# A change to a kernel

A Trainium2 kernel in raw Bass for eight cores. Each change is traced through the code before it is run; then its result is given, and at the end why.

## The inputs

From the reference program:

~~~python
kernel_name = 'mk_seq_preln_d1_jaxref_2048_7141a3'
~~~

The reference program's inputs, by name, type and shape, before any split over the cores:

~~~text
L0_attn_x: float32 [1, 16384, 2048]
L0_attn_W: float32 [2048, 2048]
L0_attn_lam_logit: float32 [4]
L0_attn_eta: float32 [4]
L0_attn_gamma: float32 [2048]
L0_attn_beta: float32 [2048]
L0_ffn_SU_ug: float32 [2048]
L0_ffn_SU_dp: float32 [8192]
L0_ffn_Wscale_ug: float32 [16384]
L0_ffn_Wscale_dp: float32 [2048]
L0_ffn_W_up: float32 [8192, 2048]
L0_ffn_W_gate: float32 [8192, 2048]
L0_ffn_W_down: float32 [2048, 8192]
~~~

## The kernel

This version passes the check below. Parts that the changes do not touch are left out, as marked.

~~~python
import numpy as np
import contextlib
import concourse.bass as bass
import concourse.mybir as mybir
from concourse.bass_utils import run_bass_kernel_spmd
F32 = mybir.dt.float32
BF16 = mybir.dt.bfloat16
AF = mybir.ActivationFunctionType
ALU = mybir.AluOpType
NCORE = 8
T = 2048
D = 2048
J = 8192
TC = T // 128
DC = D // 128
JC = J // 128
PREV = (NCORE - 1) * TC
NX = PREV + TC
NB = D // 64
NS = 4 * JC
EPS = 1e-5
SCALE = 64.0
RING = 6
FAR = 5.0e5
WH0 = 8
def tile_order():
    tiles = []
    p = 0
    for i in range(DC):
        tiles += [("W", i), ("P", p)]
        p += 1
    for j in range(TC):
        tiles.append(("O", j))
        for _ in range(6):
            tiles.append(("P", p))
            p += 1
    return tiles
TILES = tile_order()
XTILES = [(k, kind, i) for k, (kind, i) in enumerate(TILES) if kind != "W"]
OWN_AT = [n for n, (_, kind, _) in enumerate(XTILES) if kind == "O"]
PREV_AT = [n for n, (_, kind, _) in enumerate(XTILES) if kind == "P"]
SLOTS = [(0, 0), (0, 1), (1, 0), (1, 1), (0, 2), (1, 2), (0, 3), (1, 3)]
SLOTS += [(jc, g) for jc in range(2, JC) for g in range(4)]
LAST_SLOT = [max(n for n, s in enumerate(SLOTS) if s[0] == jc) for jc in range(JC)]
def build_nc():
    nc = bass.Bass("TRN2", target_bir_lowering=False)
    xfull = nc.dram_tensor("xfull", [PREV * 128, D], F32, kind="ExternalInput")
    xown = nc.dram_tensor("xown", [T, D], F32, kind="ExternalInput")
    wzT = nc.dram_tensor("wzT", [D, D], F32, kind="ExternalInput")
    wug = nc.dram_tensor("wug", [2 * JC, 128, DC * 128], F32, kind="ExternalInput")
    wdn = nc.dram_tensor("wdn", [NB, 128, JC * 64], F32, kind="ExternalInput")
    cpain = nc.dram_tensor("cpain", [128, 10 + PREV], F32, kind="ExternalInput")
    cpbin = nc.dram_tensor("cpbin", [128, 385 + DC + 3 * JC], F32, kind="ExternalInput")
    cpcin = nc.dram_tensor("cpcin", [128, 256], BF16, kind="ExternalInput")
    exin = nc.dram_tensor("exin", [68, T], F32, kind="ExternalInput")
    gammain = nc.dram_tensor("gammain", [1, D], F32, kind="ExternalInput")
    betain = nc.dram_tensor("betain", [1, D], F32, kind="ExternalInput")
    wsdpin = nc.dram_tensor("wsdpin", [1, D], F32, kind="ExternalInput")
    yout = nc.dram_tensor("yout", [T, D], F32, kind="ExternalOutput")
    x2_dram = nc.dram_tensor("x2_dram", [T, D], F32, kind="Internal")
    v_dram = nc.dram_tensor("v_dram", [4, 128, JC, 512], BF16, kind="Internal")
    wdh_dram = nc.dram_tensor("wdh_dram", [NB, 128, JC, 64], BF16, kind="Internal")
    top = contextlib.ExitStack()
    def sem(name):
        return top.enter_context(nc.semaphore(name))
    def sb(name, shape, dt=F32):
        return top.enter_context(nc.sbuf_tensor(name, shape, dt))
    def ps(stack, name, shape, dt=F32):
        return stack.enter_context(nc.psum_tensor(name, shape, dt))
    s_lam = sem("s_lam")
    s_const = sem("s_const")
    s_t = [sem(f"s_t{i}") for i in range(RING)]
    s_gb = sem("s_gb")
    s_x = [sem(f"s_x{i}") for i in range(3)]
    s_x2st = [sem(f"s_x2st{i}") for i in range(3)]
# ... lines 76 to 83 left out
    s_y = [sem(f"s_y{i}") for i in range(8)]
    pe_x = sem("pe_x")
    pe_xt = sem("pe_xt")
    pe_z = sem("pe_z")
# ... lines 88 to 94 left out
    pe_q = sem("pe_q")
    dv_step = sem("dv_step")
    dv_ew = sem("dv_ew")
    dv_set = sem("dv_set")
    dv_bn = sem("dv_bn")
    dv_mv = sem("dv_mv")
    dv_wz = sem("dv_wz")
    dv_pp = sem("dv_pp")
    dv_clm = sem("dv_clm")
    dv_hbn = sem("dv_hbn")
# ... lines 105 to 119 left out
    ac_xb = sem("ac_xb")
    ac_xt = sem("ac_xt")
    ac_z = sem("ac_z")
# ... lines 123 to 131 left out
    gp_rs = sem("gp_rs")
    gp_w4 = sem("gp_w4")
    gp_xb = sem("gp_xb")
    gp_hrs = sem("gp_hrs")
    gp_nb = sem("gp_nb")
    cpc_s = sb("cpc_s", [128, 256], BF16)
    h128_s = cpc_s[:, 0:128]
    i128b_s = cpc_s[:, 128:256]
    lnl = sb("lnl", [128, 5])
    nhalf = sb("nhalf", [128, 2])
    bmat = sb("bmat", [128, 128], BF16)
    amat = sb("amat", [68, T], BF16)
    clpad = sb("clpad", [128, 132], BF16)
    pppad = sb("pppad", [128, DC * 68], BF16)
    ew = sb("ew", [128, 4 * PREV])
    w4b = [sb(f"w4b{i}", [128, 4], BF16) for i in range(8)]
    mv = sb("mv", [128, 2 * NX])
    rs = sb("rs", [128, NX])
    veps = sb("veps", [128, 2])
    bst = [sb(f"bst{i}", [128, 24]) for i in range(3)]
    vscT = sb("vscT", [128, JC])
    wsgT = sb("wsgT", [128, JC])
    suT = sb("suT", [128, DC])
    K = 1024
    arena = nc.sbuf_base
    def at(name, shape, dt, off):
        return nc.alloc_sbuf_tensor_at(name, shape, dt, offset=arena + off)
    wz = at("wz", [128, DC * D], BF16, 0)
    ring = [at(f"ring{i}", [128, D], F32, (64 + 8 * i) * K) for i in range(RING)]
    xb = [at(f"xb{i}", [128, D], BF16, (112 + 4 * i) * K) for i in range(4)]
    z = [at(f"z{j}", [128, D], BF16, (128 + 4 * j) * K) for j in range(TC)]
    xnT = [at(f"xnT{i}", [128, D], BF16, (188 + 4 * i) * K) for i in range(2)]
    ex_s = at("ex_s", [68, T], F32, 128 * K)
# ... lines 165 to 173 left out
    dec = [at(f"dec{k}", [128, 128], F32, (148 + k) * K) for k in range(4)]
    cpa_s = at("cpa_s", [128, 10 + PREV], F32, 152 * K)
    lam_s = cpa_s[:, 0:10]
    expo_s = cpa_s[:, 10:10 + PREV]
    uT_s = at("uT_s", [128, DC * T], BF16, 0)
    xt = [at(f"xt{i}", [128, D], F32, (64 + 8 * i) * K) for i in range(3)]
    hg = at("hg", [128, D], F32, 88 * K)
    xh = [at(f"xh{i}", [128, D], BF16, (96 + 4 * i) * K) for i in range(4)]
    gam_b = at("gam_b", [128, D], F32, 112 * K)
    bet_b = at("bet_b", [128, D], F32, 120 * K)
# ... lines 184 to 200 left out
        pp = ps(st, "pp", [128, 512])
# ... lines 202 to 214 left out
    def hmv(j):
        return mv[:, 2 * j:2 * j + 2]
    def stat(name, j):
        col = 64 + 16 * ("sum", "ssq", "m2", "sqm", "var", "veps", "hrs", "xrs", "nb").index(name) + j
        return mv[:, col:col + 1]
    def wr_mov(i, k):
        return wr[i][:, :].rearrange("p (b c d) -> p b c d", b=8, c=4)[:, :, k, :]
    def wh_product(n, part):
        b, k = (n - 7 - WH0) // 5, (n - 7 - WH0) % 5
        return 8 * b + 2 * k + part if 0 <= b < NB and k < 4 else None
    def ut_done(g, p):
        return (16 * g + 2 * p + 2, 0) if g < 3 else (48 + 2 * (p // 2 + 1), 2 * ((p + 1) // 2))
    def uh_done(g, c):
        return (16 * g + c + 1, 0) if g < 3 else (48 + c // 2 + 1, (c + 1) // 2)
    def pe_program(pe):
        def prev_sums(n):
            i = XTILES[n][2]
            pe.wait_ge(gp_w4, i + 1)
            pe.wait_ge(ac_xb, n + 1)
            for c in range(DC):
                ins = pe.matmul(pp[:, 4 * c:4 * c + 4], xb[n % 4][:, c * 128:(c + 1) * 128],
                                w4b[i % 8][:, :], start=(i == 0 and c == 0),
                                stop=(i == PREV - 1 and c == DC - 1))
            ins.then_inc(pe_x, 1)
        def own_transposes(j, half):
            n = OWN_AT[j]
            pe.wait_ge(ac_xb, n + 1)
            if 2 * j + half:
                pe.wait_ge(ac_xt, 2 * j + half)
            for c in range(8 * half, 8 * half + 8):
                ins = pe.transpose(pt[:, (c % 8) * 128:(c % 8 + 1) * 128],
                                   xb[n % 4][:, c * 128:(c + 1) * 128], i128b_s)
                if half and c == 14:
                    ins.then_inc(pe_x, 1)
            ins.then_inc(pe_xt, 1)
        def own_z(j, first, last):
            for i in range(first, last):
                q, c = i // DC, i % DC
                m = 4 * j + q
                if i == 0:
                    pe.wait_ge(ac_xt, 2 * j + 2)
                    pe.wait_ge(dv_wz, DC)
                if c == 0 and m >= 2:
                    pe.wait_ge(ac_z, m - 1)
                ins = pe.matmul(pz[m % 2][:, :], xnT[j % 2][:, c * 128:(c + 1) * 128],
                                wz[:, c * D + q * 512:c * D + (q + 1) * 512],
                                start=(c == 0), stop=(c == DC - 1))
                if c == DC - 1:
                    ins.then_inc(pe_z, 1)
        def own_state(j, s):
            pe.wait_ge(ac_z, 4 * j + s + 1)
            ins = pe.matmul(pcl[s][0:68, :], clpad[:, 64 - 4 * j:132 - 4 * j],
                            z[j][:, s * 512:(s + 1) * 512], start=(j == 0), stop=(j == TC - 1))
            if s == 3 or j == TC - 1:
                ins.then_inc(pe_cl, 1)
        for n in range(NX):
            kind, i = XTILES[n][1:]
            back = [n - a for a in OWN_AT if a <= n]
            j, d = len(back) - 1, back[-1] if back else None
            if kind == "O":
                if j:
                    own_z(j - 1, 54, 64)
                else:
                    pe.wait_ge(s_const, 16 * 3)
                own_transposes(j, 0)
                continue
            if d == 1:
                own_transposes(j, 1)
            prev_sums(n)
            if d == 1 and j:
                if j == 1:
                    pe.wait_ge(dv_set, 1)
                for s in range(4):
                    own_state(j - 1, s)
            if d is not None and d >= 2:
                own_z(j, 0 if d == 2 else 11 * d - 23, 11 * d - 12)
        own_z(TC - 1, 54, 64)
        pe.wait_ge(dv_pp, 1)
        for s in range(4):
            for c in range(DC):
                pe.matmul(pcl[s][0:68, :], pppad[:, c * 68:(c + 1) * 68],
                          wz[:, c * D + s * 512:c * D + (s + 1) * 512], start=False, stop=False)
            own_state(TC - 1, s)
        def h_half(n):
            j, hh = n // 2, n % 2
            if n < 2:
                pe.wait_ge(dv_clm, 2 * hh + 2)
            if n == 1 or n == 2:
                pe.wait_ge(dv_clm, 4)
            if n >= 3:
                pe.wait_ge(dv_hg, n - 2)
            for s in range(2):
# ... lines 307 to 309 left out
                ins = pe.matmul(ph[n % 3][:, q], amat[:, j * 128:(j + 1) * 128], clm[:, e],
                                start=False, stop=True)
            ins.then_inc(pe_h, 1)
        def u_evacuated(done, sems):
            for want, s in zip(done, sems):
                if want:
                    pe.wait_ge(s, want)
        def u_transposes(g, p):
            pe.wait_ge(ac_xh, 4 * g + 4)
            if p >= 2:
                u_evacuated(ut_done(g, p - 2), (ac_ut, dv_ut))
            elif g:
                u_evacuated(uh_done(g - 1, DC - 2 + p), (ac_uh, dv_uh))
            for c in (2 * p, 2 * p + 1):
                for t in range(4):
                    q = (c % 2) * 512 + t * 128
                    ins = pe.transpose(put[p % 2][:, q:q + 128], xh[t][:, c * 128:(c + 1) * 128],
                                       i128b_s)
            ins.then_inc(pe_ut, 1)
        def u_hadamard(g, c):
            u_evacuated(ut_done(g, max(c // 2, 6 + c if c < 2 else 0)), (ac_ut, dv_ut))
            if c >= 2:
                u_evacuated(uh_done(g, c - 2), (ac_uh, dv_uh))
            u0 = c * T + g * 512
            pe.matmul(puh[c % 2][:, :], h128_s, uT_s[:, u0:u0 + 512],
                      start=True, stop=True).then_inc(pe_uh, 1)
# ... lines 336 to 344 left out
        def wh_matmul(n, part):
            m = wh_product(n, part)
            if m is None:
                return
            b, i = m // 8, m % 8
            pe.wait_ge(dv_wh, b + 1)
            if m >= 2:
                pe.wait_ge(ac_wh, m - 1)
            pe.matmul(pw[part][:, :], h128_s, wbf[b % 2][:, i * 512:(i + 1) * 512],
                      start=True, stop=True).then_inc(pe_wh, 1)
        def beside(n, quarter):
            if n == 2:
                u_transposes(3, 2 * quarter)
                u_transposes(3, 2 * quarter + 1)
            elif n == 3:
                for c in range(4 * quarter, 4 * quarter + 4):
                    u_hadamard(3, c)
            elif quarter % 2:
                wh_matmul(n, quarter // 2)
        def ug_products(out, w, g, n, part, done):
            for c in range(DC):
                ins = pe.matmul(out[:, :], wcb[w][:, c * 128:(c + 1) * 128],
                                uT_s[:, c * T + g * 512:c * T + (g + 1) * 512],
                                start=(c == 0), stop=(c == DC - 1))
                if c == 7:
                    beside(n, 2 * part)
            ins.then_inc(done, 1)
            beside(n, 2 * part + 1)
        for n, (jc, g) in enumerate(SLOTS):
# ... lines 374 to 384 left out
        for grp in range(16):
# ... lines 386 to 392 left out
            for quad in range(16):
# ... lines 394 to 397 left out
                for k in range(4):
                    c = quad * 4 + k
                    for t in range(4):
                        ins = pe.matmul(pd[grp % 2][t][:, :],
                                        vb[tb % 2][:, c * 512 + t * 128:c * 512 + (t + 1) * 128],
                                        wr_mov(n % 8, k), start=(c == 0), stop=(c == JC - 1))
                ins.then_inc(pe_q, 1)
    def dve_program(dv):
        steps = [0]
        def step(ins):
            steps[0] += 1
            ins.then_inc(dv_step, 1)
        def wait_step():
            dv.wait_ge(dv_step, steps[0])
        def weights_of_earlier():
            for k in range(4):
                dv.wait_ge(ac_ew, k + 1)
                e = ew[:, :].rearrange("p (i k) -> p i k", k=4)[:, :, k]
                dv.scalar_tensor_tensor(e, expo_s, FAR, e,
                                        ALU.is_lt, ALU.mult).then_inc(dv_ew, 1)
        def matrices():
            dv.wait_ge(s_const, 16 * 3)
            step(dv.memset(clpad[:, :], 0.0))
            step(dv.memset(pppad[:, :], 0.0))
            dv.wait_ge(ac_ex, 4)
            step(dv.tensor_scalar(bmf[:, :], dec[0][:, :], lam_s[:, 5:6], None, ALU.mult))
            for k in range(1, 4):
                wait_step()
                step(dv.scalar_tensor_tensor(bmf[:, :], dec[k][:, :], lam_s[:, 5 + k:6 + k],
                                             bmf[:, :], ALU.mult, ALU.add))
            wait_step()
            step(dv.tensor_mul(bmf[:, :], bmf[:, :], mge_s))
            wait_step()
            step(dv.tensor_add(bmat[:, :], bmf[:, :], i128f_s))
            for k in range(4):
                dv.wait_ge(ac_ex, 5 + k)
                step(dv.tensor_copy(clpad[:, 64 + k:65 + k], dec[k][:, 0:1]))
            dv.wait_ge(ac_ex, 9)
            step(dv.scalar_tensor_tensor(extmp[:, :], ex_s[:, :], FAR, extmp[:, :],
                                         ALU.is_lt, ALU.mult))
            step(dv.scalar_tensor_tensor(vscT[:, :], wsup_s, SCALE, sudp_s,
                                         ALU.mult, ALU.mult))
            step(dv.tensor_scalar(wsgT[:, :], wsg_s, SCALE, None, ALU.mult))
            step(dv.tensor_scalar(suT[:, :], su_s, 1.0 / (SCALE * float(np.sqrt(D))), None,
                                  ALU.mult))
            wait_step()
            dv.tensor_scalar(amat[:, :], extmp[:, :], lam_s[0:68, 9:10], None,
                             ALU.mult).then_inc(dv_set, 1)
        def aggregate(n):
            dv.wait_ge(dv_bn, n + 1)
            dv.bn_aggr(mv[:, 2 * n:2 * n + 2], bst[n % 3][:, :]).then_inc(dv_mv, 1)
        n = 0
        for k, (kind, i) in enumerate(TILES):
            r = k % RING
            dv.wait_ge(s_t[r], 16 * (k // RING + 1))
            if kind == "W":
                dv.tensor_scalar(wz[:, i * D:(i + 1) * D], ring[r][:, :], -1.0, None,
                                 ALU.mult).then_inc(dv_wz, 1)
                continue
            if n >= 3:
                dv.wait_ge(dv_mv, n - 2)
            for s in range(4):
                ins = dv.bn_stats(bst[n % 3][:, 6 * s:6 * s + 6],
                                  ring[r][:, s * 512:(s + 1) * 512])
            ins.then_inc(dv_bn, 1)
            if n:
                aggregate(n - 1)
            if n == 1:
                weights_of_earlier()
            if n == 10:
                matrices()
            n += 1
        aggregate(NX - 1)
        dv.wait_ge(pe_x, NX)
        dv.tensor_copy(pppad[:, :].rearrange("p (c m) -> p c m", m=68)[:, :, 64:68],
                       pp[:, 0:64].rearrange("p (c k) -> p c k", k=4)).then_inc(dv_pp, 1)
        for s in range(4):
            dv.wait_ge(pe_cl, TC + s)
            dv.tensor_copy(clm[:, s * 512:(s + 1) * 512], pcl[s][0:68, :]).then_inc(dv_clm, 1)
        def u_butterfly(g, k):
            lvl, sub = k // 2, k % 2
            own = uT_s[:, :].rearrange("p (c t) -> p c t", t=T)[:, :, g * 512:(g + 1) * 512]
            tmp = ubf[:, :].rearrange("p (c t) -> p c t", t=512)
            src, dst = (own, tmp) if lvl % 2 == 0 else (tmp, own)
            d = 1 << lvl
            lo, hi = [src.rearrange("p (a two d) t -> p a two d t", two=2, d=d)[:, :, i, :, :]
                      for i in range(2)]
            out = dst.rearrange("p (a two d) t -> p a two d t", two=2, d=d)[:, :, sub, :, :]
# ... lines 486 to 489 left out
            if sub == 0 and (g or k):
                dv.wait_ge(dv_bu, 8 * g + k)
            (dv.tensor_sub if sub else dv.tensor_add)(out, lo, hi).then_inc(dv_bu, 1)
        for j in range(TC):
            for hh in range(2):
                dv.wait_ge(pe_h, 2 * j + hh + 1)
                for s in range(2):
                    i = 2 * hh + s
                    ins = dv.bn_stats(bst[j % 2][:, 6 * i:6 * i + 6],
                                      ph[(2 * j + hh) % 3][:, s * 512:(s + 1) * 512])
            ins.then_inc(dv_hbn, 1)
            dv.wait_ge(dv_hbn, j + 1)
            dv.bn_aggr(hmv(j), bst[j % 2][:, :]).then_inc(dv_hmv, 1)
            if j == 0:
                dv.wait_ge(s_gb, 32)
            dv.wait_ge(dv_hmv, j + 1)
            for hh in range(2):
                half = slice(hh * 1024, (hh + 1) * 1024)
                dv.scalar_tensor_tensor(hg[:, half], ph[(2 * j + hh) % 3][:, :], hmv(j)[:, 0:1],
                                        gam_b[:, half], ALU.subtract, ALU.mult).then_inc(dv_hg, 1)
            dv.wait_ge(gp_hrs, j + 1)
            dv.wait_ge(gp_xb, j + 1)
            dv.wait_ge(dv_hg, 2 * j + 2)
            dv.scalar_tensor_tensor(xt[j % 3][:, :], hg[:, :], stat("hrs", j), xt[j % 3][:, :],
                                    ALU.mult, ALU.add, accum_out=stat("sum", j)).then_inc(dv_x2, 1)
            g, part = (j - 6) // 4, (j - 6) % 4
            if g >= 0 and part < 2:
                for k in range(4 * part, 4 * part + 4):
                    u_butterfly(g, k)
        def halves(buf, dist):
            vv = buf[:, :].rearrange("p (g two q) -> p g two q", two=2, q=dist * 64)
            return vv[:, :, 0, :], vv[:, :, 1, :]
# ... lines 522 to 545 left out
        def v_of(n):
            jc, g = SLOTS[n]
            r = n % 3
            dv.wait_ge(ac_sil, n + 1)
            dv.wait_ge(pe_up, n + 1)
            if jc >= 2 and g == 0:
                dv.wait_ge(s_vst[jc % 2], 16 * (jc // 2))
            dv.scalar_tensor_tensor(vch[jc % 2][:, g * 512:(g + 1) * 512], pu[r][:, :],
                                    vscT[:, jc:jc + 1], silb[n % 2][:, :],
                                    ALU.mult, ALU.mult).then_inc(dv_v, 1)
        for n in range(2):
            v_of(n)
        for p in range(1, 8, 2):
            dv.wait_ge(pe_ut, 24 + p + 1)
            for c in (2 * p, 2 * p + 1):
                dv.tensor_scalar(uT_s[:, c * T + 1536:c * T + 2048],
                                 put[1][:, (c % 2) * 512:(c % 2 + 1) * 512],
                                 suT[:, c:c + 1], None, ALU.mult).then_inc(dv_ut, 1)
        v_of(2)
        for c in range(1, DC, 2):
# ... lines 566 to 594 left out
    def act_program(ac):
        ac.dma_start(out=cpa_s[:, :], in_=cpain[:, :]).then_inc(s_lam, 16)
        ac.dma_start(out=cpc_s[:, :], in_=cpcin[:, :]).then_inc(s_const, 16)
        ac.dma_start(out=cpb_s[:, :], in_=cpbin[:, :]).then_inc(s_const, 16)
        ac.dma_start(out=ex_s[:, :], in_=exin[:, :]).then_inc(s_const, 16)
        ac.wait_ge(gp_lam, 1)
        ac.activation(lnl[:, :], lam_s[:, 0:5], AF.Exp, scale=-1.0).then_inc(ac_lam, 1)
        ac.wait_ge(gp_lam, 2)
        ac.activation(lnl[:, :], lnl[:, :], AF.Ln).then_inc(ac_lam, 1)
        ac.wait_ge(gp_lam, 3)
        for k in range(4):
            ac.activation(ew[:, :].rearrange("p (i k) -> p i k", k=4)[:, :, k], expo_s,
                          AF.Exp, scale=lnl[:, k:k + 1]).then_inc(ac_ew, 1)
        def matrices():
            ac.wait_ge(s_const, 16 * 3)
            for k in range(4):
                ac.activation(dec[k][:, :], td_s, AF.Exp,
                              scale=lnl[:, k:k + 1]).then_inc(ac_ex, 1)
            ac.wait_ge(dv_step, 6)
            for k in range(4):
                ac.activation(dec[k][:, 0:1], rend_s, AF.Exp,
                              scale=lnl[:, k:k + 1]).then_inc(ac_ex, 1)
            ac.activation(extmp[:, :], ex_s[:, :], AF.Exp, scale=lnl[0:68, 4:5]).then_inc(ac_ex, 1)
        def own_turned(j, half):
            ac.wait_ge(pe_xt, 2 * j + half + 1)
            if half == 0 and j >= 2:
                ac.wait_ge(pe_z, 4 * (j - 1))
            ac.copy(xnT[j % 2][:, half * 1024:(half + 1) * 1024], pt[:, :]).then_inc(ac_xt, 1)
        def own_z(j, q):
            m, n = 4 * j + q, OWN_AT[j]
            if m == 0:
                ac.wait_ge(dv_set, 1)
            ac.wait_ge(pe_z, m + 1)
            ac.wait_ge(gp_rs, n // 2 + 1)
            ac.activation(z[j][:, q * 512:(q + 1) * 512], pz[m % 2][:, :], AF.Identity,
                          scale=rs[:, n:n + 1]).then_inc(ac_z, 1)
        for n in range(NX):
            k = XTILES[n][0]
            back = [n - a for a in OWN_AT if a <= n]
            j, d = len(back) - 1, back[-1] if back else None
            if d == 1 and j:
                own_z(j - 1, 3)
            ac.wait_ge(dv_mv, n + 1)
            if n >= 4:
                ac.wait_ge(pe_x, n - 3)
            ac.activation(xb[n % 4][:, :], ring[k % RING][:, :], AF.Identity,
                          bias=mv[:, 2 * n:2 * n + 1], scale=-1.0).then_inc(ac_xb, 1)
            if n == 9:
                matrices()
            if d == 0 and j:
                own_z(j - 1, 2)
            elif d == 1 or d == 2:
                own_turned(j, d - 1)
            elif d == 4 or d == 5:
                own_z(j, d - 4)
        own_z(TC - 1, 2)
        own_z(TC - 1, 3)
        def u_turned(g, p):
            ac.wait_ge(pe_ut, 8 * g + p + 1)
            for c in (2 * p, 2 * p + 1):
                ac.activation(uT_s[:, c * T + g * 512:c * T + (g + 1) * 512],
                              put[p % 2][:, (c % 2) * 512:(c % 2 + 1) * 512], AF.Identity,
                              scale=suT[:, c:c + 1]).then_inc(ac_ut, 1)
        def u_out(g, c):
            ac.wait_ge(pe_uh, 16 * g + c + 1)
            ac.copy(uT_s[:, c * T + g * 512:c * T + (g + 1) * 512],
                    puh[c % 2][:, :]).then_inc(ac_uh, 1)
        def square(j):
            ac.wait_ge(dv_x2, j + 1)
            ac.activation(z[j][:, :], xt[j % 3][:, :], AF.Square,
                          accum_out=stat("ssq", j)).then_inc(ac_sq, 1)
        def normalize(j):
            ac.wait_ge(gp_nb, j + 1)
            ac.activation(xh[j % 4][:, :], xt[j % 3][:, :], AF.Identity, bias=stat("nb", j),
                          scale=stat("xrs", j)).then_inc(ac_xh, 1)
        def cast(jc, part):
            i, h = 2 * jc + part // 2, part % 2
            ac.wait_ge(s_wst[i % 3], 16 * (i // 3 + 1))
            if jc < 2:
                ac.wait_ge(pe_h, 28)
            else:
                ac.wait_ge(pe_up, LAST_SLOT[jc - 2] + 1)
            ac.copy(wcb[i % 4][:, h * 1024:(h + 1) * 1024],
                    wst[i % 3][:, h * 1024:(h + 1) * 1024]).then_inc(ac_wc, 1)
        def silu(n):
            ac.wait_ge(pe_gate, n + 1)
            if n < 2:
                ac.wait_ge(pe_h, 2 * TC)
            else:
                ac.wait_ge(dv_v, n - 1)
            jc = SLOTS[n][0]
            ac.activation(silb[n % 2][:, :], pg[n % 3][:, :], AF.Silu,
                          scale=wsgT[:, jc:jc + 1]).then_inc(ac_sil, 1)
        def wh_out(n, part):
            m = wh_product(n, part)
            if m is None:
                return
            b, i = m // 8, m % 8
            ac.wait_ge(pe_wh, m + 1)
            if b >= 2 and i == 0:
                ac.wait_ge(s_wdh[b % 2], 16 * (b // 2))
            ac.mul(who[b % 2][:, i * 512:(i + 1) * 512], pw[part][:, :],
                   1.0 / float(np.sqrt(J))).then_inc(ac_wh, 1)
# ... lines 698 to 729 left out
        def load_x2(n):
            tb, dq, t = n // 16, n // 4 % 4, n % 4
            r = (tb * 4 + t) * 128
            if n >= 8:
                ac.wait_ge(s_y[n % 8], 16 * (n // 8))
            ac.dma_start(out=xe[n % 8][:, :],
                         in_=x2_dram[r:r + 128, dq * 512:(dq + 1) * 512]).then_inc(s_x2[n % 8], 16)
# ... lines 737 to 740 left out
        for n in range(64):
# ... lines 742 to 744 left out
            ac.dma_start(out=yout[r:r + 128, dq * 512:(dq + 1) * 512],
                         in_=xe[n % 8][:, :]).then_inc(s_y[n % 8], 16)
            if n % 4 == 3 and n + 8 < 64 + 4:
                for k in range(n + 5, n + 9):
                    if 8 <= k < 64:
                        load_x2(k)
        for i in range(8):
            ac.wait_ge(s_y[i], 16 * 8)
    def sp_program(sy):
        xcount = [0]
        for k, (kind, i) in enumerate(TILES):
            if k >= RING:
                before = TILES[k - RING]
                if before[0] == "W":
                    sy.wait_ge(dv_wz, before[1] + 1)
                else:
                    sy.wait_ge(ac_xb, xcount[0] + 1)
                    xcount[0] += 1
            src = {"W": wzT, "P": xfull, "O": xown}[kind]
            sy.dma_start(out=ring[k % RING][:, :],
                         in_=src[i * 128:(i + 1) * 128, :]).then_inc(s_t[k % RING], 16)
        def load_x(j):
            sy.dma_start(out=xt[j % 3][:, :],
                         in_=xown[j * 128:(j + 1) * 128, :]).then_inc(s_x[j % 3], 16)
        def load_w(i):
            if i >= 3:
                sy.wait_ge(ac_wc, 2 * (i - 2))
            sy.dma_start(out=wst[i % 3][:, :], in_=wug[i, :, :]).then_inc(s_wst[i % 3], 16)
        sy.wait_ge(ac_xb, NX)
        load_x(0)
        sy.wait_ge(pe_x, NX)
        sy.dma_start(out=gam_b[:, :], in_=gammain[0:1, :].broadcast_to([128, D])).then_inc(s_gb, 16)
        sy.dma_start(out=bet_b[:, :], in_=betain[0:1, :].broadcast_to([128, D])).then_inc(s_gb, 16)
        load_x(1)
        load_x(2)
        for j in range(TC):
            sy.wait_ge(dv_x2, j + 1)
            sy.dma_start(out=x2_dram[j * 128:(j + 1) * 128, :],
                         in_=xt[j % 3][:, :]).then_inc(s_x2st[j % 3], 16)
            if j + 3 < TC:
                sy.wait_ge(s_x2st[j % 3], 16 * (j // 3 + 1))
                sy.wait_ge(ac_xh, j + 1)
# ... lines 787 to 791 left out
        def load_v(tb, p):
            sy.dma_start(out=vb[tb % 2][:, p * 4096:(p + 1) * 4096],
                         in_=v_dram[tb, :, p * 8:(p + 1) * 8, :].rearrange("q c t -> q (c t)")
                         ).then_inc(s_vp[p], 16)
        def load_wr(n):
            dq, quad = n // 16 % 4, n % 16
            sy.dma_start(out=wr[n % 8][:, :].rearrange("q (b k) -> q b k", b=8),
                         in_=wdh_dram[dq * 8:(dq + 1) * 8, :, quad * 4:(quad + 1) * 4, :]
                         .rearrange("b q c d -> q b (c d)")).then_inc(s_wr[n % 8], 16)
        load_w(3)
        for i in range(3):
            sy.wait_ge(s_x2st[i], 16 * (6 if i == 0 else 5))
        sy.wait_ge(ac_xh, TC)
        sy.dma_start(out=win[:, :], in_=wdn[0, :, :]).then_inc(s_wdn, 16)
        for n in range(NS):
# ... lines 807 to 835 left out
        sy.wait_ge(ac_sil, NS)
        sy.dma_start(out=wsd_b[:, :], in_=wsdpin[0:1, :].broadcast_to([128, D])).then_inc(s_wsd, 16)
        for n in range(8, 256):
            tb, q = n // 64, n % 64
            sy.wait_ge(pe_q, n - 7)
            load_wr(n)
            if tb < 3 and q >= 16 and q % 4 == 0 and q < 48:
                if tb and q == 16:
                    sy.wait_ge(pe_q, 64 * tb)
                load_v(tb + 1, (q - 16) // 4)
    def pool_program(gp):
        steps = [0]
        def step(ins):
            steps[0] += 1
            ins.then_inc(gp_step, 1)
        def wait_step():
            gp.wait_ge(gp_step, steps[0])
        step(gp.memset(nhalf[:, :], -0.5))
        wait_step()
        gp.wait_ge(s_lam, 16)
        gp.tensor_scalar(lam_s[:, 0:5], lam_s[:, 0:5], 80.0, -80.0, ALU.min,
                         ALU.max).then_inc(gp_lam, 1)
        gp.wait_ge(ac_lam, 1)
        gp.tensor_scalar(lnl[:, :], lnl[:, :], 1.0, 1.0, ALU.add, ALU.mult).then_inc(gp_lam, 1)
        gp.wait_ge(ac_lam, 2)
        gp.tensor_scalar(lnl[:, :], lnl[:, :], -1.0, 1.0, ALU.mult, ALU.mult).then_inc(gp_lam, 1)
        for p in range(NX // 2):
            gp.wait_ge(dv_mv, 2 * p + 2)
            if p:
                gp.wait_ge(gp_rs, p)
            var = mv[:, 4 * p:4 * p + 4].rearrange("q (n two) -> q n two", two=2)[:, :, 1]
            step(gp.tensor_scalar(veps[:, :], var, EPS, 1.0, ALU.add, ALU.mult))
            wait_step()
            gp.tensor_tensor(rs[:, 2 * p:2 * p + 2], veps[:, :], nhalf[:, :],
                             ALU.pow).then_inc(gp_rs, 1)
            gp.wait_ge(gp_rs, p + 1)
            for n in (2 * p, 2 * p + 1):
                kind, i = XTILES[n][1:]
                if kind == "O":
                    continue
                if i == 0:
                    gp.wait_ge(dv_ew, 4)
                if i >= 8:
                    gp.wait_ge(pe_x, PREV_AT[i - 8] + 1)
                gp.tensor_scalar(w4b[i % 8][:, :], ew[:, 4 * i:4 * i + 4], rs[:, n:n + 1], 1.0,
                                 ALU.mult, ALU.mult).then_inc(gp_w4, 1)
        def add_beta(j):
            gp.wait_ge(s_x[j % 3], 16 * (j // 3 + 1))
            gp.tensor_tensor(xt[j % 3][:, :], xt[j % 3][:, :], bet_b[:, :],
                             ALU.add).then_inc(gp_xb, 1)
        gp.wait_ge(s_gb, 32)
        add_beta(0)
        add_beta(1)
        for j in range(TC):
            gp.wait_ge(dv_hmv, j + 1)
            step(gp.tensor_scalar(stat("veps", j), hmv(j)[:, 1:2], EPS, 1.0, ALU.add, ALU.mult))
            wait_step()
            gp.tensor_tensor(stat("hrs", j), stat("veps", j), nhalf[:, 0:1],
                             ALU.pow).then_inc(gp_hrs, 1)
            if j + 2 < TC:
                add_beta(j + 2)
# ... lines 897 to 906 left out
            gp.tensor_scalar(stat("nb", j), stat("m2", j), stat("xrs", j), -1.0, ALU.mult,
                             ALU.mult).then_inc(gp_nb, 1)
        for n in range(NS):
            jc, g = SLOTS[n]
# ... lines 911 to 933 left out
def _hadamard(n):
    h = np.array([[1.0]], dtype=np.float64)
    while h.shape[0] < n:
        h = np.block([[h, h], [h, -h]])
    return h
_NC_CACHE = [None]
def kernel(**inputs):
    import ml_dtypes
    x = np.asarray(inputs["L0_attn_x"])
    W = np.asarray(inputs["L0_attn_W"])
# ... lines 944 to 956 left out
    wzT = np.ascontiguousarray(W.T)
    def by_j(w):
        return w.reshape(JC, 128, DC, 128).transpose(0, 3, 2, 1).reshape(JC, 128, DC * 128)
    def columns(v):
        return np.ascontiguousarray(v.reshape(-1, 128).T).astype(np.float32)
# ... lines 962 to 1006 left out
~~~

## The check

Each version is built for the chip and then run in the instruction-level simulator with its race detector on. The run must end, and the outputs must be finite and agree with the reference within bounds. A version can fail by a data race, a semaphore race, a deadlock, NaN or inf, wrong values, a read of memory that it has not written, or a refusal by the build. The simulator fills memory that was never written with NaN and refuses most reads of bytes that still belong to an earlier tile. The race detector takes semaphore waits and drains, with what follows from them, as order. Queue order serves between TensorE's matmuls and transposes, except in the row-tile case below; on another engine it does not order a compute instruction's write after an earlier compute instruction's read, whatever the distance. It also counts as data races, when nothing orders them, two engines on one PSUM bank and 32-partition quadrant, reads included; two matmuls from different row tiles of one tiling mode into one bank and quadrant; and two Pool instructions in which different Q7 cores both read or both write the same 16 partitions, the cores being counted from each operand's start partition. A wait on an engine's compute instruction covers its earlier compute instructions. Most reads of SBUF or PSUM bytes last written under another tensor's name are refused, padding included.

## Change 1, to the kernel above

~~~diff
--- before.py
+++ after.py
@@ -20,25 +20,19 @@
 NS = 4 * JC
 EPS = 1e-5
 SCALE = 64.0
-RING = 6
+RING = 11
 FAR = 5.0e5
 WH0 = 8
 def tile_order():
     tiles = []
-    p = 0
-    for i in range(DC):
-        tiles += [("W", i), ("P", p)]
-        p += 1
     for j in range(TC):
         tiles.append(("O", j))
-        for _ in range(6):
-            tiles.append(("P", p))
-            p += 1
+        tiles += [("P", 7 * j + p) for p in range(7)]
     return tiles
-TILES = tile_order()
-XTILES = [(k, kind, i) for k, (kind, i) in enumerate(TILES) if kind != "W"]
-OWN_AT = [n for n, (_, kind, _) in enumerate(XTILES) if kind == "O"]
-PREV_AT = [n for n, (_, kind, _) in enumerate(XTILES) if kind == "P"]
+XTILES = tile_order()
+OWN_AT = [n for n, (kind, _) in enumerate(XTILES) if kind == "O"]
+PREV_AT = [n for n, (kind, _) in enumerate(XTILES) if kind == "P"]
+Z_BY = [0, 4, 13, 22, 31, 40, 49, 58]
 SLOTS = [(0, 0), (0, 1), (1, 0), (1, 1), (0, 2), (1, 2), (0, 3), (1, 3)]
 SLOTS += [(jc, g) for jc in range(2, JC) for g in range(4)]
 LAST_SLOT = [max(n for n, s in enumerate(SLOTS) if s[0] == jc) for jc in range(JC)]
@@ -69,7 +63,9 @@
         return stack.enter_context(nc.psum_tensor(name, shape, dt))
     s_lam = sem("s_lam")
     s_const = sem("s_const")
-    s_t = [sem(f"s_t{i}") for i in range(RING)]
+    s_w = sem("s_w")
+    s_p = [sem(f"s_p{i}") for i in range(RING)]
+    s_o = [sem("s_o0"), sem("s_o1")]
     s_gb = sem("s_gb")
     s_x = [sem(f"s_x{i}") for i in range(3)]
     s_x2st = [sem(f"s_x2st{i}") for i in range(3)]
@@ -98,7 +94,7 @@
     dv_set = sem("dv_set")
     dv_bn = sem("dv_bn")
     dv_mv = sem("dv_mv")
-    dv_wz = sem("dv_wz")
+    dv_cs = sem("dv_cs")
     dv_pp = sem("dv_pp")
     dv_clm = sem("dv_clm")
     dv_hbn = sem("dv_hbn")
@@ -144,9 +140,12 @@
     clpad = sb("clpad", [128, 132], BF16)
     pppad = sb("pppad", [128, DC * 68], BF16)
     ew = sb("ew", [128, 4 * PREV])
-    w4b = [sb(f"w4b{i}", [128, 4], BF16) for i in range(8)]
+    ones = sb("ones", [128, 128], BF16)
+    csum = sb("csum", [128, 4])
+    w8b = [sb(f"w8b{i}", [128, 8], BF16) for i in range(8)]
     mv = sb("mv", [128, 2 * NX])
-    rs = sb("rs", [128, NX])
+    rs = sb("rs", [128, 4])
+    rso = sb("rso", [128, TC])
     veps = sb("veps", [128, 2])
     bst = [sb(f"bst{i}", [128, 24]) for i in range(3)]
     vscT = sb("vscT", [128, JC])
@@ -157,8 +156,9 @@
     def at(name, shape, dt, off):
         return nc.alloc_sbuf_tensor_at(name, shape, dt, offset=arena + off)
     wz = at("wz", [128, DC * D], BF16, 0)
-    ring = [at(f"ring{i}", [128, D], F32, (64 + 8 * i) * K) for i in range(RING)]
-    xb = [at(f"xb{i}", [128, D], BF16, (112 + 4 * i) * K) for i in range(4)]
+    ring = [at(f"ring{i}", [128, D], BF16, (64 + 4 * i) * K) for i in range(RING)]
+    xo = [at(f"xo{i}", [128, D], F32, (108 + 8 * i) * K) for i in range(2)]
+    xb = at("xb", [128, D], BF16, 124 * K)
     z = [at(f"z{j}", [128, D], BF16, (128 + 4 * j) * K) for j in range(TC)]
     xnT = [at(f"xnT{i}", [128, D], BF16, (188 + 4 * i) * K) for i in range(2)]
     ex_s = at("ex_s", [68, T], F32, 128 * K)
@@ -176,8 +176,8 @@
     lam_s = cpa_s[:, 0:10]
     expo_s = cpa_s[:, 10:10 + PREV]
     uT_s = at("uT_s", [128, DC * T], BF16, 0)
-    xt = [at(f"xt{i}", [128, D], F32, (64 + 8 * i) * K) for i in range(3)]
-    hg = at("hg", [128, D], F32, 88 * K)
+    hg = at("hg", [128, D], F32, 64 * K)
+    xt = [at(f"xt{i}", [128, D], F32, (72 + 8 * i) * K) for i in range(3)]
     xh = [at(f"xh{i}", [128, D], BF16, (96 + 4 * i) * K) for i in range(4)]
     gam_b = at("gam_b", [128, D], F32, 112 * K)
     bet_b = at("bet_b", [128, D], F32, 120 * K)
@@ -228,24 +228,21 @@
         return (16 * g + c + 1, 0) if g < 3 else (48 + c // 2 + 1, (c + 1) // 2)
     def pe_program(pe):
         def prev_sums(n):
-            i = XTILES[n][2]
+            i = XTILES[n][1]
+            pe.wait_ge(s_p[i % RING], 16 * (i // RING + 1))
             pe.wait_ge(gp_w4, i + 1)
-            pe.wait_ge(ac_xb, n + 1)
             for c in range(DC):
-                ins = pe.matmul(pp[:, 4 * c:4 * c + 4], xb[n % 4][:, c * 128:(c + 1) * 128],
-                                w4b[i % 8][:, :], start=(i == 0 and c == 0),
-                                stop=(i == PREV - 1 and c == DC - 1))
-            ins.then_inc(pe_x, 1)
+                pe.matmul(pp[:, 4 * c:4 * c + 4], ring[i % RING][:, c * 128:(c + 1) * 128],
+                          w8b[i % 8][:, 0:4], start=(i == 0 and c == 0), stop=False)
+            pe.matmul(pp[:, 64:68], ones[:, :], w8b[i % 8][:, 4:8],
+                      start=False, stop=(i == PREV - 1)).then_inc(pe_x, 1)
         def own_transposes(j, half):
-            n = OWN_AT[j]
-            pe.wait_ge(ac_xb, n + 1)
+            pe.wait_ge(ac_xb, j + 1)
             if 2 * j + half:
                 pe.wait_ge(ac_xt, 2 * j + half)
             for c in range(8 * half, 8 * half + 8):
                 ins = pe.transpose(pt[:, (c % 8) * 128:(c % 8 + 1) * 128],
-                                   xb[n % 4][:, c * 128:(c + 1) * 128], i128b_s)
-                if half and c == 14:
-                    ins.then_inc(pe_x, 1)
+                                   xb[:, c * 128:(c + 1) * 128], i128b_s)
             ins.then_inc(pe_xt, 1)
         def own_z(j, first, last):
             for i in range(first, last):
@@ -253,7 +250,7 @@
                 m = 4 * j + q
                 if i == 0:
                     pe.wait_ge(ac_xt, 2 * j + 2)
-                    pe.wait_ge(dv_wz, DC)
+                    pe.wait_ge(s_w, 16 * DC)
                 if c == 0 and m >= 2:
                     pe.wait_ge(ac_z, m - 1)
                 ins = pe.matmul(pz[m % 2][:, :], xnT[j % 2][:, c * 128:(c + 1) * 128],
@@ -267,28 +264,25 @@
                             z[j][:, s * 512:(s + 1) * 512], start=(j == 0), stop=(j == TC - 1))
             if s == 3 or j == TC - 1:
                 ins.then_inc(pe_cl, 1)
+        pe.wait_ge(dv_step, 1)
         for n in range(NX):
-            kind, i = XTILES[n][1:]
-            back = [n - a for a in OWN_AT if a <= n]
-            j, d = len(back) - 1, back[-1] if back else None
-            if kind == "O":
-                if j:
-                    own_z(j - 1, 54, 64)
-                else:
+            j, d = n // 8, n % 8
+            if d == 0:
+                if j == 0:
                     pe.wait_ge(s_const, 16 * 3)
                 own_transposes(j, 0)
+                if j:
+                    own_z(j - 1, Z_BY[7], 64)
+                own_transposes(j, 1)
                 continue
-            if d == 1:
-                own_transposes(j, 1)
             prev_sums(n)
-            if d == 1 and j:
+            if d == 2 and j:
                 if j == 1:
                     pe.wait_ge(dv_set, 1)
                 for s in range(4):
                     own_state(j - 1, s)
-            if d is not None and d >= 2:
-                own_z(j, 0 if d == 2 else 11 * d - 23, 11 * d - 12)
-        own_z(TC - 1, 54, 64)
+            own_z(j, Z_BY[d - 1], Z_BY[d])
+        own_z(TC - 1, Z_BY[7], 64)
         pe.wait_ge(dv_pp, 1)
         for s in range(4):
             for c in range(DC):
@@ -417,8 +411,6 @@
                                         ALU.is_lt, ALU.mult).then_inc(dv_ew, 1)
         def matrices():
             dv.wait_ge(s_const, 16 * 3)
-            step(dv.memset(clpad[:, :], 0.0))
-            step(dv.memset(pppad[:, :], 0.0))
             dv.wait_ge(ac_ex, 4)
             step(dv.tensor_scalar(bmf[:, :], dec[0][:, :], lam_s[:, 5:6], None, ALU.mult))
             for k in range(1, 4):
@@ -446,31 +438,34 @@
         def aggregate(n):
             dv.wait_ge(dv_bn, n + 1)
             dv.bn_aggr(mv[:, 2 * n:2 * n + 2], bst[n % 3][:, :]).then_inc(dv_mv, 1)
-        n = 0
-        for k, (kind, i) in enumerate(TILES):
-            r = k % RING
-            dv.wait_ge(s_t[r], 16 * (k // RING + 1))
-            if kind == "W":
-                dv.tensor_scalar(wz[:, i * D:(i + 1) * D], ring[r][:, :], -1.0, None,
-                                 ALU.mult).then_inc(dv_wz, 1)
-                continue
+        step(dv.memset(ones[:, :], 1.0))
+        step(dv.memset(clpad[:, :], 0.0))
+        step(dv.memset(pppad[:, :], 0.0))
+        weights_of_earlier()
+        for n, (kind, i) in enumerate(XTILES):
+            if kind == "O":
+                x = xo[i % 2]
+                dv.wait_ge(s_o[i % 2], 16 * (i // 2 + 1))
+            else:
+                x = ring[i % RING]
+                dv.wait_ge(s_p[i % RING], 16 * (i // RING + 1))
             if n >= 3:
                 dv.wait_ge(dv_mv, n - 2)
             for s in range(4):
-                ins = dv.bn_stats(bst[n % 3][:, 6 * s:6 * s + 6],
-                                  ring[r][:, s * 512:(s + 1) * 512])
+                ins = dv.bn_stats(bst[n % 3][:, 6 * s:6 * s + 6], x[:, s * 512:(s + 1) * 512])
             ins.then_inc(dv_bn, 1)
             if n:
                 aggregate(n - 1)
-            if n == 1:
-                weights_of_earlier()
-            if n == 10:
+            if n == 2:
                 matrices()
-            n += 1
         aggregate(NX - 1)
-        dv.wait_ge(pe_x, NX)
-        dv.tensor_copy(pppad[:, :].rearrange("p (c m) -> p c m", m=68)[:, :, 64:68],
-                       pp[:, 0:64].rearrange("p (c k) -> p c k", k=4)).then_inc(dv_pp, 1)
+        dv.wait_ge(pe_x, PREV)
+        dv.tensor_copy(csum[:, :], pp[:, 64:68]).then_inc(dv_cs, 1)
+        dv.wait_ge(dv_cs, 1)
+        dv.tensor_sub(pppad[:, :].rearrange("p (c m) -> p c m", m=68)[:, :, 64:68],
+                      pp[:, 0:64].rearrange("p (c k) -> p c k", k=4),
+                      csum[:, :].rearrange("p (o k) -> p o k", o=1).broadcast_to([128, DC, 4])
+                      ).then_inc(dv_pp, 1)
         for s in range(4):
             dv.wait_ge(pe_cl, TC + s)
             dv.tensor_copy(clm[:, s * 512:(s + 1) * 512], pcl[s][0:68, :]).then_inc(dv_clm, 1)
@@ -610,44 +605,41 @@
             for k in range(4):
                 ac.activation(dec[k][:, :], td_s, AF.Exp,
                               scale=lnl[:, k:k + 1]).then_inc(ac_ex, 1)
-            ac.wait_ge(dv_step, 6)
+            ac.wait_ge(dv_step, 7)
             for k in range(4):
                 ac.activation(dec[k][:, 0:1], rend_s, AF.Exp,
                               scale=lnl[:, k:k + 1]).then_inc(ac_ex, 1)
             ac.activation(extmp[:, :], ex_s[:, :], AF.Exp, scale=lnl[0:68, 4:5]).then_inc(ac_ex, 1)
+        def own_centred(j):
+            n = OWN_AT[j]
+            ac.wait_ge(dv_mv, n + 1)
+            if j:
+                ac.wait_ge(pe_xt, 2 * j)
+            ac.activation(xb[:, :], xo[j % 2][:, :], AF.Identity,
+                          bias=mv[:, 2 * n:2 * n + 1], scale=-1.0).then_inc(ac_xb, 1)
         def own_turned(j, half):
             ac.wait_ge(pe_xt, 2 * j + half + 1)
             if half == 0 and j >= 2:
                 ac.wait_ge(pe_z, 4 * (j - 1))
             ac.copy(xnT[j % 2][:, half * 1024:(half + 1) * 1024], pt[:, :]).then_inc(ac_xt, 1)
         def own_z(j, q):
-            m, n = 4 * j + q, OWN_AT[j]
+            m = 4 * j + q
             if m == 0:
                 ac.wait_ge(dv_set, 1)
             ac.wait_ge(pe_z, m + 1)
-            ac.wait_ge(gp_rs, n // 2 + 1)
+            ac.wait_ge(gp_rs, j + 1)
             ac.activation(z[j][:, q * 512:(q + 1) * 512], pz[m % 2][:, :], AF.Identity,
-                          scale=rs[:, n:n + 1]).then_inc(ac_z, 1)
-        for n in range(NX):
-            k = XTILES[n][0]
-            back = [n - a for a in OWN_AT if a <= n]
-            j, d = len(back) - 1, back[-1] if back else None
-            if d == 1 and j:
+                          scale=rso[:, j:j + 1]).then_inc(ac_z, 1)
+        for j in range(TC):
+            own_centred(j)
+            own_turned(j, 0)
+            own_turned(j, 1)
+            if j == 0:
+                matrices()
+            else:
                 own_z(j - 1, 3)
-            ac.wait_ge(dv_mv, n + 1)
-            if n >= 4:
-                ac.wait_ge(pe_x, n - 3)
-            ac.activation(xb[n % 4][:, :], ring[k % RING][:, :], AF.Identity,
-                          bias=mv[:, 2 * n:2 * n + 1], scale=-1.0).then_inc(ac_xb, 1)
-            if n == 9:
-                matrices()
-            if d == 0 and j:
-                own_z(j - 1, 2)
-            elif d == 1 or d == 2:
-                own_turned(j, d - 1)
-            elif d == 4 or d == 5:
-                own_z(j, d - 4)
-        own_z(TC - 1, 2)
+            for q in range(3):
+                own_z(j, q)
         own_z(TC - 1, 3)
         def u_turned(g, p):
             ac.wait_ge(pe_ut, 8 * g + p + 1)
@@ -751,18 +743,11 @@
         for i in range(8):
             ac.wait_ge(s_y[i], 16 * 8)
     def sp_program(sy):
-        xcount = [0]
-        for k, (kind, i) in enumerate(TILES):
-            if k >= RING:
-                before = TILES[k - RING]
-                if before[0] == "W":
-                    sy.wait_ge(dv_wz, before[1] + 1)
-                else:
-                    sy.wait_ge(ac_xb, xcount[0] + 1)
-                    xcount[0] += 1
-            src = {"W": wzT, "P": xfull, "O": xown}[kind]
-            sy.dma_start(out=ring[k % RING][:, :],
-                         in_=src[i * 128:(i + 1) * 128, :]).then_inc(s_t[k % RING], 16)
+        for j in range(TC):
+            if j:
+                sy.wait_ge(ac_xb, j)
+            sy.dma_start(out=xo[j % 2][:, :],
+                         in_=xown[j * 128:(j + 1) * 128, :]).then_inc(s_o[j % 2], 16)
         def load_x(j):
             sy.dma_start(out=xt[j % 3][:, :],
                          in_=xown[j * 128:(j + 1) * 128, :]).then_inc(s_x[j % 3], 16)
@@ -770,9 +755,11 @@
             if i >= 3:
                 sy.wait_ge(ac_wc, 2 * (i - 2))
             sy.dma_start(out=wst[i % 3][:, :], in_=wug[i, :, :]).then_inc(s_wst[i % 3], 16)
-        sy.wait_ge(ac_xb, NX)
+        last = PREV - 1
+        sy.wait_ge(s_p[last % RING], 16 * (last // RING + 1))
+        sy.wait_ge(pe_x, PREV - 2)
+        sy.wait_ge(pe_xt, 2 * TC)
         load_x(0)
-        sy.wait_ge(pe_x, NX)
         sy.dma_start(out=gam_b[:, :], in_=gammain[0:1, :].broadcast_to([128, D])).then_inc(s_gb, 16)
         sy.dma_start(out=bet_b[:, :], in_=betain[0:1, :].broadcast_to([128, D])).then_inc(s_gb, 16)
         load_x(1)
@@ -850,7 +837,17 @@
             ins.then_inc(gp_step, 1)
         def wait_step():
             gp.wait_ge(gp_step, steps[0])
+        def load_prev(i):
+            if i >= RING:
+                gp.wait_ge(pe_x, i - RING + 1)
+            gp.dma_start(out=ring[i % RING][:, :],
+                         in_=xfull[i * 128:(i + 1) * 128, :]).then_inc(s_p[i % RING], 16)
         step(gp.memset(nhalf[:, :], -0.5))
+        for i in range(DC):
+            gp.dma_start(out=wz[:, i * D:(i + 1) * D],
+                         in_=wzT[i * 128:(i + 1) * 128, :]).then_inc(s_w, 16)
+        for i in range(RING):
+            load_prev(i)
         wait_step()
         gp.wait_ge(s_lam, 16)
         gp.tensor_scalar(lam_s[:, 0:5], lam_s[:, 0:5], 80.0, -80.0, ALU.min,
@@ -866,19 +863,26 @@
             var = mv[:, 4 * p:4 * p + 4].rearrange("q (n two) -> q n two", two=2)[:, :, 1]
             step(gp.tensor_scalar(veps[:, :], var, EPS, 1.0, ALU.add, ALU.mult))
             wait_step()
-            gp.tensor_tensor(rs[:, 2 * p:2 * p + 2], veps[:, :], nhalf[:, :],
-                             ALU.pow).then_inc(gp_rs, 1)
-            gp.wait_ge(gp_rs, p + 1)
-            for n in (2 * p, 2 * p + 1):
-                kind, i = XTILES[n][1:]
-                if kind == "O":
-                    continue
+            r = rs[:, 2 * (p % 2):2 * (p % 2) + 2]
+            step(gp.tensor_tensor(r, veps[:, :], nhalf[:, :], ALU.pow))
+            wait_step()
+            own = XTILES[2 * p][0] == "O"
+            if own:
+                gp.tensor_scalar(rso[:, p // 4:p // 4 + 1], r[:, 0:1], -1.0, 1.0, ALU.mult,
+                                 ALU.mult).then_inc(gp_rs, 1)
+            for n in ((2 * p + 1,) if own else (2 * p, 2 * p + 1)):
+                i = XTILES[n][1]
                 if i == 0:
                     gp.wait_ge(dv_ew, 4)
                 if i >= 8:
-                    gp.wait_ge(pe_x, PREV_AT[i - 8] + 1)
-                gp.tensor_scalar(w4b[i % 8][:, :], ew[:, 4 * i:4 * i + 4], rs[:, n:n + 1], 1.0,
-                                 ALU.mult, ALU.mult).then_inc(gp_w4, 1)
+                    gp.wait_ge(pe_x, i - 7)
+                step(gp.tensor_scalar(w8b[i % 8][:, 0:4], ew[:, 4 * i:4 * i + 4],
+                                      r[:, n % 2:n % 2 + 1], 1.0, ALU.mult, ALU.mult))
+                wait_step()
+                gp.tensor_scalar(w8b[i % 8][:, 4:8], w8b[i % 8][:, 0:4], mv[:, 2 * n:2 * n + 1],
+                                 1.0, ALU.mult, ALU.mult).then_inc(gp_w4, 1)
+                if i >= 3 and i + RING - 3 < PREV:
+                    load_prev(i + RING - 3)
         def add_beta(j):
             gp.wait_ge(s_x[j % 3], 16 * (j // 3 + 1))
             gp.tensor_tensor(xt[j % 3][:, :], xt[j % 3][:, :], bet_b[:, :],
~~~

### Trace

1. The diff in order.
- Constants: RING becomes 11; tile order becomes O followed by seven P, 16 times; W tiles leave the stream; Z_BY is new.
- Semaphores: s_t is replaced by s_w, s_p[11] and s_o[2]; dv_wz by dv_cs.
- SBUF: ones, csum, w8b (8 columns) and rso are new; rs shrinks to 4 columns.
- Arena: ring is bf16 at 64-108K, xo fp32 at 108-124K, one xb at 124-128K; hg and xt move.
- PE: prev_sums reads ring directly and adds a ones matmul into pp[:, 64:68]; pe_x now counts P tiles only; the transposes read the single xb.
- DVE: memsets move to the front; matrices at n == 2; the mean sum is subtracted into pppad.
- ACT: centres own tiles only; waits for dv_step 7; z is scaled by rso.
- SP: loads xo; new waits precede load_x(0).
- Pool: casting DMAs of wz and xfull; the loop body from `var = ...` on is rewritten, gp_rs with it.

2. Counts. TC = 16, PREV = 112, NX = 128 = 16*8. OWN_AT is 0, 8, ..., 120. P index at n = 8j+d is 7j+d-1, which matches `("P", 7 * j + p)`. SBUF names: w8b adds 64 bytes in all, ones 256, csum 16 and rso 64, while rs falls from 512 to 16, so the total shrinks.

3. Are the casting DMAs legal? `gp.dma_start(out=wz..., in_=wzT...)` takes fp32 to bf16 and is issued from Pool. The Trainium skill ties a cast during DMA to the software path from GpSimd, which this is. The ring loads follow the same path.

4. Sign and algebra. xb = mean - x, wz now holds +W, and rso = -rs, so z keeps its sign. pp[:, 0:64] holds sums of w*x, and `pe.matmul(pp[:, 64:68], ones...)` puts the sum of w*mean on every partition. The subtraction gives w*(x-mean), multiplied by +W. Only the first matmul (i == 0, c == 0) has start; columns 64:68 then find clear bits and overwrite. Consistent.

5. dv_step: memsets are steps 1, 2, 3; the bmf steps that read dec are 4 to 7. `ac.wait_ge(dv_step, 7)` covers the last read of dec[3]. PE's wait for 1 covers ones.

6. Ring reuse. load_prev(11) at i = 3 waits `pe_x >= 1`, that is, PE is done with ring 0. DVE's bn_stats on it came before dv_mv, which Pool waited for before gp_w4, which PE waited for. Ordered. Each s_p slot has one load in flight, since PE waited for the prior one.

7. xo and xb. The load of xo[0] for j = 2 waits for ac_xb 2, after ACT read it for j = 0, and DVE's stats precede dv_mv. xb is rewritten after pe_xt 2j, the second half of j-1. Both are ordered.

8. Start of the chain by hand. Pool: memset, 16 wz loads, 11 ring loads, the lam steps. ACT gives ac_ew 1..4; DVE gives dv_ew 4, then tiles n = 0, 1, 2, so dv_mv reaches 2, then enters matrices. ACT: own_centred(0) on dv_mv 1, own_turned(0, 0) and (0, 1) on pe_xt 1 and 2, then matrices. PE makes both transposes with ac_xb 1 and ac_xt 1. DVE's ac_ex waits are met, and dv_set is given. No cycle here.

9. Pool's loop, first trip. The rewritten hunk starts at `var = mv[:, 4 * p:...`. The lines above it are not in the diff and stay:
`gp.wait_ge(dv_mv, 2 * p + 2)`, `if p:`, `gp.wait_ge(gp_rs, p)`.
The old-to-new line offset is -3 both after the previous hunk (850+7 against 837+17) and at this one (866 against 863), so nothing between them changed.
p = 0: XTILES[0] is O, so own is true and rso[:, 0:1] is written with gp_rs incremented to 1. n = 1 gives w8b[0] and gp_w4 1.

10. Does anything else raise gp_rs? Formerly each trip ended `ALU.pow).then_inc(gp_rs, 1)`. Now the pow goes through `step(...)`, which increments gp_step. The sole gp_rs increment in the loop is under `if own:`, and XTILES[2p][0] == "O" only when 2p is a multiple of 8, i.e. p = 0, 4, 8, .... The left-out lines of pool_program come after this loop on the same queue, so they cannot help; ACT only waits on gp_rs in the printed lines.

11. Next trips. p = 1: dv_mv 4, then `gp_rs >= 1`, met by p = 0. Tiles n = 2, 3 (i = 1, 2) get their weights; gp_rs stays 1.
p = 2: dv_mv 6 arrives, since P tiles up to 10 are loaded; then `gp.wait_ge(gp_rs, 2)` with gp_rs at 1. The next increment is at p = 4, later on this same Pool queue. Pool stands for ever.

12. Effect elsewhere. gp_w4 stops at 3, so PE halts in prev_sums(4), where i = 3 needs gp_w4 4. By then own_z(0, ...) has reached Z_BY[3] = 22, so pe_z is 1. ACT does own_z(0, 0) with gp_rs 1 and then waits for pe_z 2. DVE uses up the loaded tiles P 0..10 and stops at the twelfth, whose load sits behind Pool's wait. SP stops on ac_xb 2 for the third own tile. Everything waits.

13. Could something fail earlier? Between start and p = 2, rs is reused by parity only at p = 2, and the readers of r are covered by a later wait_step. veps is protected by the step after pow. csum, pppad and the moved xt/hg are not reached. The left-out positions of bmf, extmp and td_s cannot be checked, but the printed tensors touched early stop at 128K except dec, ex_s and cpa_s, which did not move.

14. Weighing. Arithmetic, ring reuse and transposes hold as far as printed. The kept wait `gp_rs >= p` against one increment in four trips stops Pool at p = 2 on every schedule. The forecast is a hang.

Verdict before the run: it deadlocks (chance of passing: 2 in 100).

### Result

The version deadlocked.

~~~text
DeadlockException: Deadlock detected!
simulate(): machine quiescent with 5 timeline(s) still parked — deadlock:
  Core 0: PL waits for an instruction of its own.
  Core 0: PL is stuck at I-25795 (EventSemaphore, just before kernel.py:864): gp_rs (Sem211) is 1 and must be >= 2. PL I-25832 (TensorScalarPtr, kernel.py:871) would add 1, but comes 37 instructions after this wait, on the same engine; 14 more instructions would add to it.
  Core 0: SP is stuck at I-24747 (EventSemaphore, just before kernel.py:749): ac_xb (Sem199) is 1 and must be >= 2. ACT I-21846 (Activation, kernel.py:618) would add 1, but comes 8 instructions after I-21838, where ACT is stuck; 14 more instructions would add to it.
  Core 0: PE is stuck at I-245 (EventSemaphore, just before kernel.py:235): gp_w4 (Sem212) is 3 and must be >= 4. PL I-25802 (TensorScalarPtr, kernel.py:882) would add 1, but comes 7 instructions after I-25795, where PL is stuck; 108 more instructions would add to it.
  Core 0: ACT is stuck at I-21838 (EventSemaphore, just before kernel.py:631): pe_z (Sem166) is 1 and must be >= 2. PE I-291 (Matmult, kernel.py:256) would add 1, but comes 46 instructions after I-245, where PE is stuck; 62 more instructions would add to it.
  Core 0: DVE is stuck at I-18619 (EventSemaphore, just before kernel.py:455): s_p0 (Sem103) is 16 and must be >= 32. PL I-25804 (DMACopy, kernel.py:843) would add 16, but comes 9 instructions after I-25795, where PL is stuck; 9 more instructions would add to it.
~~~

## Trying a fix

Steps 10 and 11 found it: the message's gp_rs at 1 against 2 is Pool's kept `gp.wait_ge(gp_rs, p)` at p = 2. It guarded veps and rs reuse; the new wait_step after each pow, and after each later weight step, already supplies that order, so it goes.

~~~diff
--- before.py
+++ after.py
@@ -859,6 +859,4 @@
         for p in range(NX // 2):
             gp.wait_ge(dv_mv, 2 * p + 2)
-            if p:
-                gp.wait_ge(gp_rs, p)
             var = mv[:, 4 * p:4 * p + 4].rearrange("q (n two) -> q n two", two=2)[:, :, 1]
             step(gp.tensor_scalar(veps[:, :], var, EPS, 1.0, ALU.add, ALU.mult))
~~~

Pool no longer waits for its own later increment, and gp_rs ends at 16, which matches the wait of ACT for j + 1. Each veps read is covered before the next write. The own-tile read of r is covered by the weight step after it. Ring loads stay up to eight tiles ahead, so no new cycle appears. The remaining risk is a hidden fault in the later phases, where xt and hg moved beside left-out tensors. Chance of passing: 84 in 100.

The patched version passed the check.

The run confirms that the build, the simulation and the comparison pass with the wait gone; the patched version was not run on a chip. The patch cures the fault and gives up nothing of the change. The cause says that the wait "guarded veps and rs reuse", but the passing kernel's `rs` had NX columns and reused none. The forecast's risk beside left-out tensors was a guess.

## Why change 1 failed

The deciding rule, from the code and the message, is that an engine cannot pass a wait when the increments that the wait still lacks all stand later in that engine's own stream. Before the change the pow of every trip carried `.then_inc(gp_rs, 1)`, so trip p found the count at p; the wait for `p + 1` after that pow already ordered the next write of `veps`.

A chip would hang too: the Trainium skill's page on debugging hangs lists unsatisfiable semaphore waits as a cause.

The trace in hindsight. The forecast was right, and by the real cause. Steps 9 to 11 decided it, and step 12's account of the other engines holds.

Step 13 is false where it says "the printed tensors touched early stop at 128K except dec, ex_s and cpa_s". `xnT` lies at 188K to 196K and is written by `own_turned(0, ...)`, and `z[0]` at 128K is written by `own_z(0, 0)` before the stop. Neither moved. The same step is false where it lists `pppad` among tensors not reached: DVE clears it with `step(dv.memset(pppad[:, :], 0.0))` before its first tile. That write precedes every read of it, so the finding stands. Step 10 is loose where it says that each trip formerly ended with the pow: the wait for `p + 1` and the writes of `w4b` came after it, but the count per trip is as stated.

Step 13 left the unprinted offsets open; the patched version's pass settles that for the check. No second fault showed.

To carry over. When a change makes a semaphore's increment conditional or less frequent, recount every remaining wait on it, including waits in unchanged context lines of the same loop, for the first few trips.
